# A change to a kernel

A Trainium2 kernel in Tile for eight cores. Each change is traced through the code before it is run; then its result is given, and at the end why.

## The inputs

From the reference program:

~~~python
kernel_name = 'mk_adj_preln_d2_adj_r2_941539'
~~~

The reference program's inputs, by name, type and shape, before any split over the cores:

~~~text
x: bfloat16 [5120, 64]
adj: bfloat16 [5120, 5120]
L0_gnn_W_u: bfloat16 [64, 64]
L0_gnn_diag_u: bfloat16 [2048]
L0_gnn_par_u: bfloat16 [2]
L0_gnn_W_i: bfloat16 [64, 64]
L0_gnn_diag_i: bfloat16 [3072]
L0_gnn_par_i: bfloat16 [2]
L0_gnn_ln_gamma: bfloat16 [64]
L0_gnn_ln_beta: bfloat16 [64]
L1_gnn_W1: bfloat16 [64, 64]
L1_gnn_wih1: bfloat16 [192, 64]
L1_gnn_whh1: bfloat16 [192, 64]
L1_gnn_bih1: bfloat16 [192]
L1_gnn_bhh1: bfloat16 [192]
L1_gnn_W2: bfloat16 [64, 64]
L1_gnn_wih2: bfloat16 [192, 64]
L1_gnn_whh2: bfloat16 [192, 64]
L1_gnn_bih2: bfloat16 [192]
L1_gnn_bhh2: bfloat16 [192]
~~~

## The kernel

This version passes the check below.

~~~python
import concourse.bass as bass
from concourse import mybir
from concourse.masks import make_identity
BF = mybir.dt.bfloat16
F32 = mybir.dt.float32
ACT = mybir.ActivationFunctionType
ALU = mybir.AluOpType
ENG = mybir.EngineType
G8 = [list(range(8))]
EPS = 1e-5
IN_FLIGHT = 3
BLKS = ((0, 1), (2, 3, 4))
NB = (2, 3)
CB = ((0, 128), (128, 320))
POS = {0: 0, 3: 128, 2: 256, 4: 384, 1: 512}
MOV = {(0, 0): (0, 128), (1, 0): (128, 320), (1, 1): (320, 512), (0, 1): (512, 640)}
PIECES = (
    ((0, 0, 128, 0, 0), (1, 0, 128, 1, 0)),
    ((3, 0, 128, 0, 128), (4, 0, 128, 1, 192), (2, 0, 64, 0, 256), (2, 64, 64, 1, 128)),
)
def input_shard_spec():
    c = ("core_a", "core_b", "hbm")
    return {"x": (c, None), "adj": (c, None)}
def bcast_rows(ap, n=128):
    return bass.AP(tensor=ap.tensor, offset=ap.offset, ap=[[0, n]] + list(ap.ap))
def flat(ap):
    return ap.rearrange("p b f -> p (b f)")
def kernel(tc, ins, outs):
    nc = tc.nc
    with tc.sbuf_pool(name="big", bufs=1) as big, tc.sbuf_pool(name="wk", bufs=1) as wk, tc.psum_pool(
        name="ps", bufs=1
    ) as psum:
        buf = {
            nm: [big.tile([128, 8, 64 * NB[c]], BF, name=f"{nm}{c}") for c in range(2)]
            for nm in ("rv", "tall", "h2all", "h1all", "oall")
        }
        with tc.manual_schedule(
            engines={ENG.PE, ENG.DVE, ENG.Activation, ENG.Pool, ENG.SP}
        ), tc.collective(
            replica_groups=G8, shared_outs=[t[:] for ts in buf.values() for t in ts], sems=10
        ) as cc:
            body(tc, nc, ins, outs[0], big, wk, psum, buf, cc)
def body(tc, nc, ins, out, big, wk, psum, buf, cc):
    x, adj = ins["x"], ins["adj"]
    sem = iter(cc.sems)
    def bank(tag, shape, dt=F32, name="pt"):
        return psum.tile(shape, dt, name=name, tag=tag)
    def exchange(dst, src, **kw):
        k = next(sem)
        n = cc.remote_dma_broadcast_einops(dst[:], src, remote_sem=k, **kw)
        cc.wait_inc(k, n, acquire=[dst[:]])
    def mm(o, a, b, start, stop=True):
        nc.tensor.matmul(o, lhsT=a, rhs=b, start=start, stop=stop, skip_group_check=True)
    AG = dict(repeat="R p f -> S p R f")
    def small(dst, src):
        nc.sync.dma_start(out=dst, in_=src)
    zz = wk.tile([128, 512], BF, name="zz")
    nc.vector.memset(zz[:], 0.0)
    epsc = wk.tile([128, 1], F32, name="epsc")
    nc.vector.memset(epsc[:], EPS)
    warm = wk.tile([128, 1], F32, name="warm")
    nc.scalar.activation(warm[:], epsc[:], ACT.Sqrt)
    xo = wk.tile([128, 5, 64], BF, name="xo")
    small(xo[:], x[:, :].rearrange("(b p) f -> p b f", p=128))
    dg = wk.tile([40, 128], BF, name="dg")
    W0 = wk.tile([128, 64], BF, name="W0")
    par = wk.tile([128, 4], BF, name="par")
    gb = wk.tile([128, 2, 64], BF, name="gb")
    brow = wk.tile([12, 2, 64], BF, name="brow")
    wl = [
        (wk.tile([64, 64], BF, name=f"W{l}"), wk.tile([64, 6, 2, 64], BF, name=f"wcat{l}")) for l in range(2)
    ]
    def dup(ap, outer):
        return bass.AP(tensor=ap.tensor, offset=ap.offset, ap=outer + [[0, 2], [1, 64]])
    def gru_small(l):
        jobs = [lambda: small(wl[l][0][:], ins[f"L1_gnn_W{l + 1}"][:, :])]
        for i, nm in enumerate(("wih", "whh")):
            for h in range(2):
                jobs.append(
                    lambda i=i, nm=nm, h=h: small(
                        wl[l][1][:, 3 * i : 3 * i + 3, h, :],
                        ins[f"L1_gnn_{nm}{l + 1}"][:, :].rearrange("(g o) d -> o g d", g=3),
                    )
                )
        for i, nm in enumerate(("bih", "bhh")):
            r = 6 * l + 3 * i
            jobs.append(
                lambda r=r, nm=nm: small(
                    brow[r : r + 3, :, :], dup(ins[f"L1_gnn_{nm}{l + 1}"][:], [[64, 3]])
                )
            )
        return jobs
    after = {
        0: [
            lambda: small(dg[0:16, :], ins["L0_gnn_diag_u"][:].rearrange("(g p) -> g p", p=128)),
            lambda: small(dg[16:40, :], ins["L0_gnn_diag_i"][:].rearrange("(g p) -> g p", p=128)),
            lambda: small(par[:, 0:2], bcast_rows(ins["L0_gnn_par_u"][:])),
            lambda: small(par[:, 2:4], bcast_rows(ins["L0_gnn_par_i"][:])),
        ],
        1: [
            lambda: small(W0[0:64, :], ins["L0_gnn_W_u"][:, :]),
            lambda: small(W0[64:128, :], ins["L0_gnn_W_i"][:, :]),
        ],
        4: [
            lambda: small(gb[:, 0, :], bcast_rows(ins["L0_gnn_ln_gamma"][:])),
            lambda: small(gb[:, 1, :], bcast_rows(ins["L0_gnn_ln_beta"][:])),
        ],
    }
    jobs = gru_small(0) + gru_small(1)
    for i in range(7):
        after[5 + i] = jobs[2 * i : 2 * i + 2]
    L = [[None] * 8 for _ in range(2)]
    adj_dmas = []
    for c in (1, 0):
        w, c0 = 128 * NB[c], 128 * BLKS[c][0]
        for S in range(8):
            t = big.tile([128, 5, w], BF, name=f"L{c}{S}")
            d = nc.sync.dma_start(
                out=t[:], in_=adj[:, 640 * S + c0 : 640 * S + c0 + w].rearrange("(b p) j -> p b j", p=128)
            )
            if len(adj_dmas) >= IN_FLIGHT:
                tc.add_manual_dep(
                    d.ins,
                    adj_dmas[-IN_FLIGHT].ins.name,
                    mybir.DependencyInfo(mybir.DependencyClass.Sync, mybir.DependencyReason.DATA),
                    reason="bound the loads in flight, so that exchanges get through",
                )
            for j in after.get(len(adj_dmas), ()):
                j()
            adj_dmas.append(d)
            L[c][S] = t
    ident = wk.tile([128, 128], BF, name="ident")
    make_identity(nc, ident[:])
    bd = [[wk.tile([128, 3, 128], BF, name=f"bd{l}{i}") for i in range(2)] for l in range(2)]
    for l in range(2):
        for i in range(2):
            nc.gpsimd.memset(bd[l][i][:], 0.0)
    D = wk.tile([128, 40], F32, name="D")
    mk = wk.tile([128, 40], F32, name="mk")
    for hf in range(2):
        sl = slice(64 * hf, 64 * hf + 64)
        nc.vector.memset(mk[sl, 0:16], 1.0 - hf)
        nc.vector.memset(mk[sl, 16:40], 1.0 * hf)
    pid = nc.vector.partition_id()
    def spin(o, n, start=True):
        for _ in range(n):
            nc.tensor.matmul(o, lhsT=zz[:, 0:128], rhs=zz[:, 0 : o.shape[-1]], start=start, stop=True, skip_group_check=True)
    dum0 = bank("p0", [128, 512], name="dum")
    spin(dum0[:], 8)
    def ln_stats(src, nm, n):
        st = wk.tile([128, n, 6], F32, name=f"st{nm}")
        mv = wk.tile([128, n, 2], F32, name=f"mv{nm}")
        rstd = wk.tile([128, n], F32, name=f"rstd{nm}")
        for b in range(n):
            nc.vector.bn_stats(out=st[:, b, :], in_=src[:, b, :])
        for b in range(n):
            nc.vector.bn_aggr(out=mv[:, b, :], in_=st[:, b, :])
        nc.scalar.activation(rstd[:], mv[:, :, 1], ACT.Sqrt, bias=epsc[:])
        return mv, rstd, wk.tile([128, n, 64], F32, name=f"xc{nm}")
    def ln_relu(src, nm, n, out, between=None):
        mv, rstd, u = ln_stats(src, nm, n)
        nc.vector.tensor_tensor(u[:], src[:], mv[:, :, 0:1].to_broadcast([128, n, 64]), ALU.subtract)
        if between:
            between()
        nc.vector.reciprocal(rstd[:], rstd[:])
        nc.vector.scalar_tensor_tensor(
            out, u[:], 0.0, rstd[:].unsqueeze(2).to_broadcast([128, n, 64]), ALU.max, ALU.mult
        )
        return rstd
    P = [big.tile([128, 8, 64 * NB[c]], BF, name=f"P{c}") for c in range(2)]
    AT = [[None] * 5 for _ in range(8)]
    cnt = [0, 0]
    def transposes(c, S, act):
        for i, b in enumerate(BLKS[c]):
            at = big.tile([128, 640], BF, name=f"AT{S}_{b}")
            pT = bank(f"T{cnt[0] % 3}", [128, 640], BF, name="pT")
            cnt[0] += 1
            for k in range(5):
                nc.tensor.transpose(
                    pT[:, POS[k] : POS[k] + 128], in_=L[c][S][:, k, 128 * i : 128 * i + 128], identity=ident[:]
                )
            if act[i]:
                nc.scalar.copy(at[:], pT[:])
            else:
                nc.vector.tensor_copy(at[:], pT[:])
            AT[S][b] = at
    def pass1(c, Ss):
        n = NB[c]
        tp = bank(f"t{cnt[1] % 2}", [128, len(Ss), n, 64], name="tp")
        cnt[1] += 1
        for s, S in enumerate(Ss):
            for i in range(n):
                for k in range(5):
                    mm(
                        tp[:, s, i, :],
                        L[c][S][:, k, 128 * i : 128 * i + 128],
                        e[:, k, :],
                        start=(s == 0 and i == 0 and k == 0),
                        stop=(k == 4),
                    )
        nc.vector.tensor_copy(P[c][:, Ss[0] : Ss[0] + len(Ss), :], tp[:].rearrange("p s b f -> p s (b f)"))
    def a2a(c):
        exchange(buf["rv"][c], P[c][:], rearrange="R p S f -> S p R f")
    def t_gather(c, tm):
        exchange(buf["tall"][c], tm[:], **AG)
    def tsum(c):
        ts = bank("p0", [128, 64 * NB[c]], name="tsum")
        for R in range(8):
            mm(ts[:], ident[:], buf["rv"][c][:, R, :], start=(R == 0), stop=(R == 7))
        tm = wk.tile([128, 64 * NB[c]], BF, name=f"tm{c}")
        nc.vector.tensor_copy(tm[:], ts[:])
        t_gather(c, tm)
    def tsum_pool(c):
        w, rv = 64 * NB[c], buf["rv"][c]
        a = wk.tile([128, 4, w], F32, name="tsa")
        tm = wk.tile([128, w], BF, name=f"tm{c}")
        nc.gpsimd.tensor_tensor(a[:], rv[:, 0:4, :], rv[:, 4:8, :], ALU.add)
        nc.gpsimd.tensor_tensor(a[:, 0:2, :], a[:, 0:2, :], a[:, 2:4, :], ALU.add)
        nc.gpsimd.tensor_tensor(tm[:], a[:, 0, :], a[:, 1, :], ALU.add)
        t_gather(c, tm)
    dgp = bank("hA", [128, 40], BF, name="dgp")
    nc.tensor.transpose(dgp[:], in_=dg[:], identity=ident[0:40, 0:40])
    pp = wk.tile([128, 2], F32, name="pp")
    sd = wk.tile([128, 5], F32, name="sd")
    mo = wk.tile([128, 5], F32, name="mo")
    hd = wk.tile([128, 5, 2, 64], BF, name="hd")
    h = hd[:, :, 0, :]
    ln_relu(xo, "x", 5, h, lambda: nc.vector.tensor_copy(mo[:], mk[:, bass.ds(pid * 5, 5)]))
    nc.vector.tensor_copy(hd[:, :, 1, :], h)
    parv = par[:].rearrange("p (a b) -> p a b", b=2)
    nc.vector.tensor_tensor(pp[:], parv[:, :, 0], parv[:, :, 1], ALU.mult)
    transposes(1, 0, (1, 1, 1))
    hTp0 = bank("hB", [128, 5, 128], BF, name="hTp0")
    for b in range(5):
        nc.tensor.transpose(hTp0[:, b, :], in_=hd[:, b].rearrange("p v f -> p (v f)"), identity=ident[:])
    hT0 = wk.tile([128, 5, 128], BF, name="hT0")
    nc.vector.tensor_tensor(hT0[:], hTp0[:], mo[:].unsqueeze(2).to_broadcast([128, 5, 128]), ALU.mult)
    nc.vector.tensor_scalar(D[:, 0:16], dgp[:, 0:16], pp[:, 0:1], None, ALU.mult)
    nc.vector.tensor_scalar(D[:, 16:40], dgp[:, 16:40], pp[:, 1:2], None, ALU.mult)
    nc.vector.tensor_copy(sd[:], D[:, bass.ds(pid * 5, 5)])
    transposes(1, 1, (1, 1, 1))
    ep = bank("hA", [128, 5, 64], name="ep")
    for b in range(5):
        mm(ep[:, b, :], hT0[:, b, :], W0[:], start=(b == 0))
    e = wk.tile([128, 5, 64], BF, name="e")
    for b in range(5):
        nc.vector.scalar_tensor_tensor(e[:, b, :], ep[:, b, :], sd[:, b : b + 1], h[:, b, :], ALU.mult, ALU.add)
    base = wk.tile([128, 5, 64], F32, name="base")
    nc.gpsimd.tensor_tensor(base[:], xo[:], h, ALU.add)
    nc.gpsimd.tensor_tensor(base[:], base[:], gb[:, 1:2, :].to_broadcast([128, 5, 64]), ALU.add)
    gru = []
    bst = wk.tile([128, 12], F32, name="bst")
    def prep1(l):
        W, wcat = wl[l]
        wTp = bank("p0", [128, 8, 64], BF, name="wTp")
        for g in range(6):
            nc.tensor.transpose(
                wTp[:, g, :], in_=wcat[:, g].rearrange("p a b -> p (a b)"), identity=ident[0:64, 0:64]
            )
        nc.tensor.transpose(wTp[0:64, 6, :], in_=W[:], identity=ident[0:64, 0:64])
        WT = wk.tile([64, 2, 64], BF, name=f"WT{l}")
        nc.scalar.copy(WT[:], wTp[0:64, 6:7, :].to_broadcast([64, 2, 64]))
        wiT = wk.tile([64, 192], BF, name=f"wiT{l}")
        nc.scalar.copy(wiT[:], wTp[0:64, 0:3, :].rearrange("p g o -> p (g o)"))
        for hf in range(2):
            sl = slice(64 * hf, 64 * hf + 64)
            nc.scalar.copy(bd[l][1][sl, :, sl], wTp[sl, 3:6, :])
        return WT, wiT
    def prep2(l, WT, wiT):
        bdi, bdh = bd[l]
        Wcp = bank("T2", [128, 3, 64], name="Wcp")
        mm(Wcp[:].rearrange("p g o -> p (g o)"), WT[:].rearrange("p a b -> p (a b)"), wiT[:], start=True)
        for hf in range(2):
            sl = slice(64 * hf, 64 * hf + 64)
            nc.scalar.copy(bdi[sl, :, sl], Wcp[sl, :, :])
    def prep_bias():
        bp = bank("p0", [128, 12], BF, name="bp")
        nc.tensor.transpose(bp[:], in_=brow[:].rearrange("p a b -> p (a b)"), identity=ident[0:12, 0:12])
        nc.scalar.copy(bst[:], bp[:])
        for l in range(2):
            bs = wk.tile([128, 5], F32, name=f"bs{l}")
            o = 6 * l
            nc.gpsimd.tensor_tensor(bs[:, 0:1], bst[:, o : o + 1], bst[:, o + 3 : o + 4], ALU.add)
            nc.gpsimd.tensor_tensor(bs[:, 2:3], bst[:, o + 1 : o + 2], bst[:, o + 4 : o + 5], ALU.add)
            nc.gpsimd.tensor_scalar(bs[:, 1:2], bs[:, 2:3], -1.0, None, ALU.mult)
            nc.gpsimd.tensor_copy(bs[:, 3:4], bst[:, o + 2 : o + 3])
            nc.gpsimd.tensor_copy(bs[:, 4:5], bst[:, o + 5 : o + 6])
            gru.append((bd[l][0], bd[l][1], bs))
    transposes(1, 2, (1, 0, 1))
    pass1(1, (0, 1))
    transposes(1, 3, (0, 1, 0))
    pass1(1, (2, 3))
    transposes(1, 4, (1, 0, 1))
    pass1(1, (4, 5))
    transposes(1, 5, (0, 1, 0))
    pass1(1, (6,))
    pass1(1, (7,))
    a2a(1)
    transposes(1, 6, (1, 0, 1))
    transposes(1, 7, (0, 1, 0))
    transposes(0, 0, (1, 0))
    pass1(0, (0, 1))
    tsum_pool(1)
    transposes(0, 1, (1, 0))
    transposes(0, 2, (1, 0))
    pass1(0, (2, 3))
    transposes(0, 3, (1, 0))
    prep_bias()
    pass1(0, (4, 5))
    transposes(0, 4, (1, 0))
    pass1(0, (6,))
    pass1(0, (7,))
    a2a(0)
    for S in (5, 6, 7):
        transposes(0, S, (1, 0))
    tall = buf["tall"]
    hh = [bank(f"h{'AB'[c]}", [128, NB[c], 64], name=f"hh{c}") for c in range(2)]
    def pass2(cin, co, first, last):
        for ko, k in enumerate(BLKS[co]):
            for S in range(8):
                for i, b in enumerate(BLKS[cin]):
                    mm(
                        hh[co][:, ko, :],
                        AT[S][b][:, POS[k] : POS[k] + 128],
                        tall[cin][:, S, 64 * i : 64 * i + 64],
                        start=(first and S == 0 and i == 0 and ko == 0),
                        stop=(last and S == 7 and b == BLKS[cin][-1]),
                    )
    tsum(0)
    pass2(1, 0, True, False)
    pass2(0, 0, False, True)
    pass2(1, 1, True, False)
    pass2(0, 1, False, True)
    x1 = [wk.tile([128, NB[c], 64], F32, name=f"x1{c}") for c in range(2)]
    hT = wk.tile([128, 320], BF, name="hT")
    h2 = [wk.tile([128, NB[c], 64], BF, name=f"h2{c}") for c in range(2)]
    for c in range(2):
        n, b0 = NB[c], BLKS[c][0]
        mv, rstd, u = ln_stats(hh[c], f"g{c}", n)
        for b in range(n):
            nc.vector.scalar_tensor_tensor(
                u[:, b, :], hh[c][:, b, :], mv[:, b, 0:1], gb[:, 0, :], ALU.subtract, ALU.mult
            )
        nc.vector.reciprocal(rstd[:], rstd[:])
        for b in range(n):
            nc.vector.scalar_tensor_tensor(
                x1[c][:, b, :], u[:, b, :], rstd[:, b : b + 1], base[:, b0 + b, :], ALU.mult, ALU.add
            )
        if c == 1:
            w0 = prep1(0)
        rs2 = ln_relu(x1[c], f"y{c}", n, h2[c][:])
        exchange(buf["h2all"][c], flat(h2[c][:]), **AG)
    nc.scalar.activation(warm[:], rs2[:, 0:1], ACT.Sigmoid)
    ov = out[:, :].rearrange("(s b p) f -> p s b f", p=128, b=5)
    hall = buf["h2all"]
    W = [CB[c][1] - CB[c][0] for c in range(2)]
    for l in range(2):
        bdi, bdh, bs = gru[l]
        hTn = wk.tile([128, 320], BF, name="hTn") if l == 0 else None
        sp = [bank(("hA", "hB")[c], [128, W[c]], name=f"sp{c}") for c in range(2)]
        def agg(cin, co, S, i, b):
            for hf in range(2):
                m0, m1 = MOV[co, hf]
                mm(
                    sp[co][64 * hf : 64 * hf + 64, :],
                    hall[cin][:, S, 64 * i : 64 * i + 64],
                    AT[S][b][:, m0:m1],
                    start=(cin == 0 and S == 0 and i == 0),
                    stop=(cin == 1 and S == 7 and i == NB[1] - 1),
                )
        for S in range(8):
            for i, b in enumerate(BLKS[0]):
                for co in range(2):
                    agg(0, co, S, i, b)
        if l == 0:
            hTp = bank("T2", [128, 320], name="hTp")
            for c in range(2):
                for b, p0, w, hf, c0 in PIECES[c]:
                    mm(
                        hTp[64 * hf : 64 * hf + 64, c0 : c0 + w],
                        h2[c][:, b - BLKS[c][0], :],
                        ident[:, p0 : p0 + w],
                        start=(c == 0),
                    )
            nc.vector.tensor_copy(hT[:], hTp[:])
        if l == 0:
            prep2(0, *w0)
            w1 = prep1(1)
        rz = [bank(("T0", "T1")[c], [128, 2, W[c]], name=f"rz{c}") for c in range(2)]
        nn = [bank(("t0", "t1")[c], [128, 2, W[c]], name=f"nn{c}") for c in range(2)]
        def gh(c):
            cs = slice(*CB[c])
            for g, (d, i) in enumerate(((rz, 0), (rz, 1), (nn, 0))):
                mm(d[c][:, i, :], bdh[:, g, :], hT[:, cs], start=(i == 0), stop=False)
        def gi(c, copy):
            sT = wk.tile([128, W[c]], BF, name=f"sT{l}{c}")
            copy(sT[:], sp[c][:])
            for g, (d, i) in enumerate(((rz, 0), (rz, 1), (nn, 1))):
                mm(d[c][:, i, :], bdi[:, g, :], sT[:], start=False)
        def gates(c):
            cs, w, v = slice(*CB[c]), W[c], f"{l}{c}"
            r = wk.tile([128, w], BF, name="r" + v)
            nc.scalar.activation(r[:], rz[c][:, 0, :], ACT.Sigmoid, bias=bs[:, 0:1])
            q = wk.tile([128, w], F32, name="q" + v)
            nc.vector.scalar_tensor_tensor(q[:], nn[c][:, 0, :], bs[:, 4:5], r[:], ALU.add, ALU.mult)
            nc.vector.tensor_tensor(q[:], q[:], nn[c][:, 1, :], ALU.add)
            z = wk.tile([128, w], BF, name="z" + v)
            nc.scalar.activation(z[:], rz[c][:, 1, :], ACT.Sigmoid, bias=bs[:, 2:3])
            omz = wk.tile([128, w], BF, name="omz" + v)
            nc.scalar.activation(omz[:], rz[c][:, 1, :], ACT.Sigmoid, bias=bs[:, 1:2], scale=-1.0)
            nt = wk.tile([128, w], BF, name="n" + v)
            nc.scalar.activation(nt[:], q[:], ACT.Tanh, bias=bs[:, 3:4])
            zh = wk.tile([128, w], BF, name="zh" + v)
            nc.vector.tensor_tensor(zh[:], z[:], hT[:, cs], ALU.mult)
            no = wk.tile([128, w], BF, name="no" + v)
            nc.vector.tensor_tensor(no[:], nt[:], omz[:], ALU.mult)
            return zh, no
        def to_rows(c, nat, src, k):
            for pi, (b, p0, pw, hf, c0) in enumerate(PIECES[c]):
                mm(
                    nat[p0 : p0 + pw, b - BLKS[c][0], :],
                    src[:, c0 - CB[c][0] : c0 - CB[c][0] + pw],
                    ident[:, 64 * hf : 64 * hf + 64],
                    start=(k == 0 and pi == 0),
                    stop=(k == 1),
                )
        def finish(c, nat, zh, no):
            cs, n = slice(*CB[c]), NB[c]
            if l == 0:
                h1 = wk.tile([128, n, 64], BF, name=f"h1{c}")
                nc.vector.tensor_relu(h1[:], nat[:])
                exchange(buf["h1all"][c], flat(h1[:]), **AG)
            else:
                o = wk.tile([128, n, 64], BF, name=f"o{c}")
                nc.vector.scalar_tensor_tensor(o[:], nat[:], 0.0, x1[c][:], ALU.max, ALU.add)
                oall = buf["oall"][c]
                exchange(oall, flat(o[:]), **AG)
                for i, b in enumerate(BLKS[c]):
                    nc.sync.dma_start(out=ov[:, :, b], in_=oall[:, :, 64 * i : 64 * i + 64])
        gh(0)
        gh(1)
        fi, se = (0, 1) if l == 0 else (1, 0)
        jb = [(S, i, b) for S in range(8) for i, b in enumerate(BLKS[1])]
        for t in jb:
            agg(1, fi, *t)
        for t in jb[:8]:
            agg(1, se, *t)
        gi(fi, nc.vector.tensor_copy)
        zh0, no0 = gates(fi)
        nat0 = bank("p0", [128, NB[fi], 64], name="nat")
        for t in jb[8:20]:
            agg(1, se, *t)
        to_rows(fi, nat0, zh0, 0)
        for t in jb[20:]:
            agg(1, se, *t)
        to_rows(fi, nat0, no0, 1)
        finish(fi, nat0, zh0, no0)
        gi(se, nc.scalar.copy)
        zh1, no1 = gates(se)
        if l == 0:
            prep2(1, *w1)
        nat1 = bank("T2", [128, NB[se], 64], name="nat")
        to_rows(se, nat1, zh1, 0)
        to_rows(se, nat1, no1, 1)
        finish(se, nat1, zh1, no1)
        if l == 0:
            for c, zh, no in ((fi, zh0, no0), (se, zh1, no1)):
                cs = slice(*CB[c])
                nc.vector.tensor_tensor(hTn[:, cs], zh[:], no[:], ALU.add)
                nc.vector.tensor_relu(hTn[:, cs], hTn[:, cs])
            hT, hall = hTn, buf["h1all"]
~~~

## The check

Each version is built for the chip and then run in the instruction-level simulator with its race detector on. The run must end, and the outputs must be finite and agree with the reference within bounds. A version can fail by a data race, a semaphore race, a deadlock, NaN or inf, wrong values, a read of memory that it has not written, or a refusal by the build. The simulator fills memory that was never written with NaN and refuses most reads of bytes that still belong to an earlier tile. Tile gives a tile its slot at its first write; tiles of one tag take their slots in the order in which the code first writes them, while other ready work may be reordered; a deadlock over slots is found when the kernel is built.

## Change 1, to the kernel above

~~~diff
--- before.py
+++ after.py
@@ -12,11 +12,11 @@
 BLKS = ((0, 1), (2, 3, 4))
 NB = (2, 3)
 CB = ((0, 128), (128, 320))
-POS = {0: 0, 3: 128, 2: 256, 4: 384, 1: 512}
+POS = {0: 0, 2: 128, 3: 256, 4: 384, 1: 512}
 MOV = {(0, 0): (0, 128), (1, 0): (128, 320), (1, 1): (320, 512), (0, 1): (512, 640)}
 PIECES = (
     ((0, 0, 128, 0, 0), (1, 0, 128, 1, 0)),
-    ((3, 0, 128, 0, 128), (4, 0, 128, 1, 192), (2, 0, 64, 0, 256), (2, 64, 64, 1, 128)),
+    ((2, 0, 128, 0, 128), (4, 0, 128, 1, 192), (3, 0, 64, 0, 256), (3, 64, 64, 1, 128)),
 )
 def input_shard_spec():
     c = ("core_a", "core_b", "hbm")
@@ -52,6 +52,13 @@
     def mm(o, a, b, start, stop=True):
         nc.tensor.matmul(o, lhsT=a, rhs=b, start=start, stop=stop, skip_group_check=True)
     AG = dict(repeat="R p f -> S p R f")
+    def after_ins(i, earlier):
+        tc.add_manual_dep(
+            i.ins,
+            earlier.ins.name,
+            mybir.DependencyInfo(mybir.DependencyClass.Sync, mybir.DependencyReason.DATA),
+            reason="order of the transfers",
+        )
     def small(dst, src):
         nc.sync.dma_start(out=dst, in_=src)
     zz = wk.tile([128, 512], BF, name="zz")
@@ -106,9 +113,7 @@
             lambda: small(gb[:, 1, :], bcast_rows(ins["L0_gnn_ln_beta"][:])),
         ],
     }
-    jobs = gru_small(0) + gru_small(1)
-    for i in range(7):
-        after[5 + i] = jobs[2 * i : 2 * i + 2]
+    after[15] = gru_small(0) + gru_small(1)
     L = [[None] * 8 for _ in range(2)]
     adj_dmas = []
     for c in (1, 0):
@@ -119,12 +124,7 @@
                 out=t[:], in_=adj[:, 640 * S + c0 : 640 * S + c0 + w].rearrange("(b p) j -> p b j", p=128)
             )
             if len(adj_dmas) >= IN_FLIGHT:
-                tc.add_manual_dep(
-                    d.ins,
-                    adj_dmas[-IN_FLIGHT].ins.name,
-                    mybir.DependencyInfo(mybir.DependencyClass.Sync, mybir.DependencyReason.DATA),
-                    reason="bound the loads in flight, so that exchanges get through",
-                )
+                after_ins(d, adj_dmas[-IN_FLIGHT])
             for j in after.get(len(adj_dmas), ()):
                 j()
             adj_dmas.append(d)
@@ -216,7 +216,8 @@
         tm = wk.tile([128, w], BF, name=f"tm{c}")
         nc.gpsimd.tensor_tensor(a[:], rv[:, 0:4, :], rv[:, 4:8, :], ALU.add)
         nc.gpsimd.tensor_tensor(a[:, 0:2, :], a[:, 0:2, :], a[:, 2:4, :], ALU.add)
-        nc.gpsimd.tensor_tensor(tm[:], a[:, 0, :], a[:, 1, :], ALU.add)
+        d = nc.gpsimd.tensor_tensor(tm[:], a[:, 0, :], a[:, 1, :], ALU.add)
+        after_ins(d, adj_dmas[-2])
         t_gather(c, tm)
     dgp = bank("hA", [128, 40], BF, name="dgp")
     nc.tensor.transpose(dgp[:], in_=dg[:], identity=ident[0:40, 0:40])
@@ -274,7 +275,7 @@
             sl = slice(64 * hf, 64 * hf + 64)
             nc.scalar.copy(bdi[sl, :, sl], Wcp[sl, :, :])
     def prep_bias():
-        bp = bank("p0", [128, 12], BF, name="bp")
+        bp = bank("T2", [128, 12], BF, name="bp")
         nc.tensor.transpose(bp[:], in_=brow[:].rearrange("p a b -> p (a b)"), identity=ident[0:12, 0:12])
         nc.scalar.copy(bst[:], bp[:])
         for l in range(2):
@@ -305,25 +306,28 @@
     transposes(0, 2, (1, 0))
     pass1(0, (2, 3))
     transposes(0, 3, (1, 0))
-    prep_bias()
     pass1(0, (4, 5))
     transposes(0, 4, (1, 0))
     pass1(0, (6,))
+    transposes(0, 5, (1, 0))
     pass1(0, (7,))
     a2a(0)
-    for S in (5, 6, 7):
+    for S in (6, 7):
         transposes(0, S, (1, 0))
     tall = buf["tall"]
-    hh = [bank(f"h{'AB'[c]}", [128, NB[c], 64], name=f"hh{c}") for c in range(2)]
+    hA = bank("hA", [128, 2, 64], name="hh")
+    hh = {0: hA[:, 0, :], 1: hA[:, 1, :]}
+    for b, tag in ((2, "t0"), (3, "t1"), (4, "hB")):
+        hh[b] = bank(tag, [128, 64], name="hh")[:]
     def pass2(cin, co, first, last):
-        for ko, k in enumerate(BLKS[co]):
+        for k in BLKS[co]:
             for S in range(8):
                 for i, b in enumerate(BLKS[cin]):
                     mm(
-                        hh[co][:, ko, :],
+                        hh[k],
                         AT[S][b][:, POS[k] : POS[k] + 128],
                         tall[cin][:, S, 64 * i : 64 * i + 64],
-                        start=(first and S == 0 and i == 0 and ko == 0),
+                        start=(first and S == 0 and i == 0 and k != 1),
                         stop=(last and S == 7 and b == BLKS[cin][-1]),
                     )
     tsum(0)
@@ -336,136 +340,211 @@
     h2 = [wk.tile([128, NB[c], 64], BF, name=f"h2{c}") for c in range(2)]
     for c in range(2):
         n, b0 = NB[c], BLKS[c][0]
-        mv, rstd, u = ln_stats(hh[c], f"g{c}", n)
+        st = wk.tile([128, n, 6], F32, name=f"stg{c}")
+        mv = wk.tile([128, n, 2], F32, name=f"mvg{c}")
+        rstd = wk.tile([128, n], F32, name=f"rstdg{c}")
+        u = wk.tile([128, n, 64], F32, name=f"ug{c}")
+        def center(b):
+            nc.vector.scalar_tensor_tensor(
+                u[:, b, :], hh[b0 + b], mv[:, b, 0:1], gb[:, 0, :], ALU.subtract, ALU.mult
+            )
         for b in range(n):
-            nc.vector.scalar_tensor_tensor(
-                u[:, b, :], hh[c][:, b, :], mv[:, b, 0:1], gb[:, 0, :], ALU.subtract, ALU.mult
-            )
+            nc.vector.bn_stats(out=st[:, b, :], in_=hh[b0 + b])
+            nc.vector.bn_aggr(out=mv[:, b, :], in_=st[:, b, :])
+            if b < n - 1:
+                center(b)
+        nc.scalar.activation(rstd[:], mv[:, :, 1], ACT.Sqrt, bias=epsc[:])
+        center(n - 1)
         nc.vector.reciprocal(rstd[:], rstd[:])
         for b in range(n):
             nc.vector.scalar_tensor_tensor(
                 x1[c][:, b, :], u[:, b, :], rstd[:, b : b + 1], base[:, b0 + b, :], ALU.mult, ALU.add
             )
         if c == 1:
+            prep_bias()
             w0 = prep1(0)
         rs2 = ln_relu(x1[c], f"y{c}", n, h2[c][:])
         exchange(buf["h2all"][c], flat(h2[c][:]), **AG)
     nc.scalar.activation(warm[:], rs2[:, 0:1], ACT.Sigmoid)
-    ov = out[:, :].rearrange("(s b p) f -> p s b f", p=128, b=5)
-    hall = buf["h2all"]
     W = [CB[c][1] - CB[c][0] for c in range(2)]
-    for l in range(2):
+    hall = (buf["h2all"], buf["h1all"])
+    hTs = (hT, wk.tile([128, 320], BF, name="hTn"))
+    x1d = [nc.dram_tensor(f"x1d{c}", [128 * NB[c], 64], F32)[:, :] for c in range(2)]
+    x1p = [wk.tile([128, NB[c], 64], F32, name=f"x1p{c}") for c in range(2)]
+    class Layer:
+        pass
+    def layer(l):
+        y = Layer()
         bdi, bdh, bs = gru[l]
-        hTn = wk.tile([128, 320], BF, name="hTn") if l == 0 else None
-        sp = [bank(("hA", "hB")[c], [128, W[c]], name=f"sp{c}") for c in range(2)]
+        y.sp = [bank(("T0", "T1")[c], [128, W[c]], name=f"sp{c}") for c in range(2)]
         def agg(cin, co, S, i, b):
             for hf in range(2):
                 m0, m1 = MOV[co, hf]
                 mm(
-                    sp[co][64 * hf : 64 * hf + 64, :],
-                    hall[cin][:, S, 64 * i : 64 * i + 64],
+                    y.sp[co][64 * hf : 64 * hf + 64, :],
+                    hall[l][cin][:, S, 64 * i : 64 * i + 64],
                     AT[S][b][:, m0:m1],
                     start=(cin == 0 and S == 0 and i == 0),
                     stop=(cin == 1 and S == 7 and i == NB[1] - 1),
                 )
-        for S in range(8):
-            for i, b in enumerate(BLKS[0]):
-                for co in range(2):
-                    agg(0, co, S, i, b)
-        if l == 0:
-            hTp = bank("T2", [128, 320], name="hTp")
-            for c in range(2):
-                for b, p0, w, hf, c0 in PIECES[c]:
-                    mm(
-                        hTp[64 * hf : 64 * hf + 64, c0 : c0 + w],
-                        h2[c][:, b - BLKS[c][0], :],
-                        ident[:, p0 : p0 + w],
-                        start=(c == 0),
-                    )
-            nc.vector.tensor_copy(hT[:], hTp[:])
-        if l == 0:
-            prep2(0, *w0)
-            w1 = prep1(1)
-        rz = [bank(("T0", "T1")[c], [128, 2, W[c]], name=f"rz{c}") for c in range(2)]
-        nn = [bank(("t0", "t1")[c], [128, 2, W[c]], name=f"nn{c}") for c in range(2)]
+        y.agg = agg
+        def psum():
+            y.rz = [bank(("hA", "hB")[c], [128, 2, W[c]], name=f"rz{c}") for c in range(2)]
+            y.nn = [bank(("t0", "t1")[c], [128, 2, W[c]], name=f"nn{c}") for c in range(2)]
         def gh(c):
             cs = slice(*CB[c])
-            for g, (d, i) in enumerate(((rz, 0), (rz, 1), (nn, 0))):
-                mm(d[c][:, i, :], bdh[:, g, :], hT[:, cs], start=(i == 0), stop=False)
+            for g, (d, i) in enumerate(((y.rz, 0), (y.rz, 1), (y.nn, 0))):
+                mm(d[c][:, i, :], bdh[:, g, :], hTs[l][:, cs], start=(i == 0), stop=False)
         def gi(c, copy):
             sT = wk.tile([128, W[c]], BF, name=f"sT{l}{c}")
-            copy(sT[:], sp[c][:])
-            for g, (d, i) in enumerate(((rz, 0), (rz, 1), (nn, 1))):
+            y.last = copy(sT[:], y.sp[c][:])
+            for g, (d, i) in enumerate(((y.rz, 0), (y.rz, 1), (y.nn, 1))):
                 mm(d[c][:, i, :], bdi[:, g, :], sT[:], start=False)
-        def gates(c):
-            cs, w, v = slice(*CB[c]), W[c], f"{l}{c}"
-            r = wk.tile([128, w], BF, name="r" + v)
-            nc.scalar.activation(r[:], rz[c][:, 0, :], ACT.Sigmoid, bias=bs[:, 0:1])
-            q = wk.tile([128, w], F32, name="q" + v)
-            nc.vector.scalar_tensor_tensor(q[:], nn[c][:, 0, :], bs[:, 4:5], r[:], ALU.add, ALU.mult)
-            nc.vector.tensor_tensor(q[:], q[:], nn[c][:, 1, :], ALU.add)
-            z = wk.tile([128, w], BF, name="z" + v)
-            nc.scalar.activation(z[:], rz[c][:, 1, :], ACT.Sigmoid, bias=bs[:, 2:3])
-            omz = wk.tile([128, w], BF, name="omz" + v)
-            nc.scalar.activation(omz[:], rz[c][:, 1, :], ACT.Sigmoid, bias=bs[:, 1:2], scale=-1.0)
-            nt = wk.tile([128, w], BF, name="n" + v)
-            nc.scalar.activation(nt[:], q[:], ACT.Tanh, bias=bs[:, 3:4])
-            zh = wk.tile([128, w], BF, name="zh" + v)
-            nc.vector.tensor_tensor(zh[:], z[:], hT[:, cs], ALU.mult)
-            no = wk.tile([128, w], BF, name="no" + v)
-            nc.vector.tensor_tensor(no[:], nt[:], omz[:], ALU.mult)
-            return zh, no
-        def to_rows(c, nat, src, k):
-            for pi, (b, p0, pw, hf, c0) in enumerate(PIECES[c]):
+        y.psum, y.gh, y.gi = psum, gh, gi
+        T = {}
+        for c in range(2):
+            for nm, dt in (("r", BF), ("q", F32), ("z", BF), ("omz", BF), ("n", BF), ("zh", BF), ("no", BF)):
+                T[nm, c] = wk.tile([128, W[c]], dt, name=f"{nm}{l}{c}")
+        def sig(c):
+            nc.scalar.activation(T["r", c][:], y.rz[c][:, 0, :], ACT.Sigmoid, bias=bs[:, 0:1])
+            nc.scalar.activation(T["z", c][:], y.rz[c][:, 1, :], ACT.Sigmoid, bias=bs[:, 2:3])
+            nc.scalar.activation(T["omz", c][:], y.rz[c][:, 1, :], ACT.Sigmoid, bias=bs[:, 1:2], scale=-1.0)
+        def q(c):
+            t = T["q", c]
+            nc.vector.scalar_tensor_tensor(t[:], y.nn[c][:, 0, :], bs[:, 4:5], T["r", c][:], ALU.add, ALU.mult)
+            nc.vector.tensor_tensor(t[:], t[:], y.nn[c][:, 1, :], ALU.add)
+        def tanh(c):
+            nc.scalar.activation(T["n", c][:], T["q", c][:], ACT.Tanh, bias=bs[:, 3:4])
+        def zh(c):
+            nc.vector.tensor_tensor(T["zh", c][:], T["z", c][:], hTs[l][:, slice(*CB[c])], ALU.mult)
+        def no(c):
+            nc.vector.tensor_tensor(T["no", c][:], T["n", c][:], T["omz", c][:], ALU.mult)
+        y.sig, y.q, y.tanh, y.zh, y.no = sig, q, tanh, zh, no
+        y.T = T
+        def to_rows(c, nat, k):
+            src, c00 = T[("zh", "no")[k], c], CB[c][0]
+            if l == 0:
+                pieces = [
+                    (b - BLKS[c][0], p0, pw, hf, slice(c0 - c00, c0 - c00 + pw)) for b, p0, pw, hf, c0 in PIECES[c]
+                ]
+            else:
+                n = NB[c]
+                pieces = [
+                    (b, 64 * hf, 64, hf, slice(b, b + 63 * n + 1, n)) for b in range(n) for hf in range(2)
+                ]
+            for pi, (b, p0, pw, hf, cs) in enumerate(pieces):
                 mm(
-                    nat[p0 : p0 + pw, b - BLKS[c][0], :],
-                    src[:, c0 - CB[c][0] : c0 - CB[c][0] + pw],
+                    nat[p0 : p0 + pw, b, :],
+                    src[:, cs],
                     ident[:, 64 * hf : 64 * hf + 64],
-                    start=(k == 0 and pi == 0),
+                    start=(k == 0 and pi <= l),
                     stop=(k == 1),
                 )
-        def finish(c, nat, zh, no):
-            cs, n = slice(*CB[c]), NB[c]
-            if l == 0:
-                h1 = wk.tile([128, n, 64], BF, name=f"h1{c}")
-                nc.vector.tensor_relu(h1[:], nat[:])
-                exchange(buf["h1all"][c], flat(h1[:]), **AG)
-            else:
-                o = wk.tile([128, n, 64], BF, name=f"o{c}")
-                nc.vector.scalar_tensor_tensor(o[:], nat[:], 0.0, x1[c][:], ALU.max, ALU.add)
-                oall = buf["oall"][c]
-                exchange(oall, flat(o[:]), **AG)
-                for i, b in enumerate(BLKS[c]):
-                    nc.sync.dma_start(out=ov[:, :, b], in_=oall[:, :, 64 * i : 64 * i + 64])
-        gh(0)
-        gh(1)
-        fi, se = (0, 1) if l == 0 else (1, 0)
-        jb = [(S, i, b) for S in range(8) for i, b in enumerate(BLKS[1])]
-        for t in jb:
-            agg(1, fi, *t)
-        for t in jb[:8]:
-            agg(1, se, *t)
-        gi(fi, nc.vector.tensor_copy)
-        zh0, no0 = gates(fi)
-        nat0 = bank("p0", [128, NB[fi], 64], name="nat")
-        for t in jb[8:20]:
-            agg(1, se, *t)
-        to_rows(fi, nat0, zh0, 0)
-        for t in jb[20:]:
-            agg(1, se, *t)
-        to_rows(fi, nat0, no0, 1)
-        finish(fi, nat0, zh0, no0)
-        gi(se, nc.scalar.copy)
-        zh1, no1 = gates(se)
-        if l == 0:
-            prep2(1, *w1)
-        nat1 = bank("T2", [128, NB[se], 64], name="nat")
-        to_rows(se, nat1, zh1, 0)
-        to_rows(se, nat1, no1, 1)
-        finish(se, nat1, zh1, no1)
-        if l == 0:
-            for c, zh, no in ((fi, zh0, no0), (se, zh1, no1)):
-                cs = slice(*CB[c])
-                nc.vector.tensor_tensor(hTn[:, cs], zh[:], no[:], ALU.add)
-                nc.vector.tensor_relu(hTn[:, cs], hTn[:, cs])
-            hT, hall = hTn, buf["h1all"]
+        y.to_rows = to_rows
+        return y
+    JA = [(S, i, b) for S in range(8) for i, b in enumerate(BLKS[0])]
+    JB = [(S, i, b) for S in range(8) for i, b in enumerate(BLKS[1])]
+    def a_in(y, lo, hi):
+        for t in JA[lo:hi]:
+            for co in range(2):
+                y.agg(0, co, *t)
+    def b_in(y, co, lo, hi):
+        for t in JB[lo:hi]:
+            y.agg(1, co, *t)
+    def h1_out(c, nat):
+        h1 = wk.tile([128, NB[c], 64], BF, name=f"h1{c}")
+        nc.vector.tensor_relu(h1[:], nat[:])
+        exchange(buf["h1all"][c], flat(h1[:]), **AG)
+    def o_out(c, nat):
+        o = wk.tile([128, NB[c], 64], BF, name=f"o{c}")
+        nc.vector.scalar_tensor_tensor(o[:], nat[:], 0.0, x1p[c][:], ALU.max, ALU.add)
+        oall = buf["oall"][c]
+        exchange(oall, flat(o[:]), **AG)
+        n, b0 = NB[c], BLKS[c][0]
+        ov = out[:, :].rearrange("(s r) f -> s r f", s=8)[:, 128 * b0 : 128 * (b0 + n), :]
+        nc.sync.dma_start(out=ov.rearrange("s (p b) f -> p s (b f)", b=n), in_=oall[:])
+    def nat_bank(c, tag):
+        return bank(tag, [128, NB[c], 64], name="nat")
+    y = layer(0)
+    a_in(y, 0, 8)
+    prep2(0, *w0)
+    a_in(y, 8, 16)
+    hTp = bank("T2", [128, 320], name="hTp")
+    for c in range(2):
+        for b, p0, w, hf, c0 in PIECES[c]:
+            mm(
+                hTp[64 * hf : 64 * hf + 64, c0 : c0 + w],
+                h2[c][:, b - BLKS[c][0], :],
+                ident[:, p0 : p0 + w],
+                start=(c == 0),
+            )
+    nc.vector.tensor_copy(hT[:], hTp[:])
+    w1 = prep1(1)
+    y.psum()
+    y.gh(0)
+    y.gh(1)
+    b_in(y, 0, 0, 24)
+    b_in(y, 1, 0, 4)
+    y.gi(0, nc.vector.tensor_copy)
+    for c in range(2):
+        st = nc.sync.dma_start(out=x1d[c].rearrange("(b p) f -> p b f", p=128), in_=x1[c][:])
+        after_ins(st, y.last)
+        ld = nc.sync.dma_start(out=x1p[c][:], in_=x1d[c].rearrange("(p b) f -> p b f", b=NB[c]))
+        after_ins(ld, st)
+    y.sig(0)
+    y.q(0)
+    y.tanh(0)
+    y.zh(0)
+    y.no(0)
+    nat0 = nat_bank(0, "p0")
+    b_in(y, 1, 4, 18)
+    y.to_rows(0, nat0, 0)
+    b_in(y, 1, 18, 24)
+    y.to_rows(0, nat0, 1)
+    h1_out(0, nat0)
+    y.gi(1, nc.scalar.copy)
+    y.sig(1)
+    y.q(1)
+    y.tanh(1)
+    y.zh(1)
+    y.no(1)
+    prep2(1, *w1)
+    nat1 = nat_bank(1, "T2")
+    y2 = layer(1)
+    a_in(y2, 0, 4)
+    y.to_rows(1, nat1, 0)
+    a_in(y2, 4, 6)
+    y.to_rows(1, nat1, 1)
+    h1_out(1, nat1)
+    for c in range(2):
+        cs = slice(*CB[c])
+        nc.vector.tensor_tensor(hTs[1][:, cs], y.T["zh", c][:], y.T["no", c][:], ALU.add)
+        nc.vector.tensor_relu(hTs[1][:, cs], hTs[1][:, cs])
+    y = y2
+    a_in(y, 6, 16)
+    y.psum()
+    y.gh(0)
+    y.gh(1)
+    b_in(y, 1, 0, 24)
+    b_in(y, 0, 0, 5)
+    y.gi(1, nc.vector.tensor_copy)
+    y.sig(1)
+    y.q(1)
+    y.zh(1)
+    b_in(y, 0, 5, 24)
+    y.gi(0, nc.scalar.copy)
+    y.tanh(1)
+    y.no(1)
+    y.sig(0)
+    nat1 = nat_bank(1, "p0")
+    y.to_rows(1, nat1, 0)
+    y.to_rows(1, nat1, 1)
+    y.q(0)
+    o_out(1, nat1)
+    y.tanh(0)
+    y.zh(0)
+    y.no(0)
+    nat0 = nat_bank(0, "T2")
+    y.to_rows(0, nat0, 0)
+    y.to_rows(0, nat0, 1)
+    o_out(0, nat0)
~~~

### Trace

1. Hunks in order.
 - `POS` and `PIECES`: blocks 2 and 3 swap places in the `AT` columns and in the `hT` pieces.
 - `after_ins`: wraps the manual dependency. `after[15]` now takes all 14 GRU loads.
 - `tsum_pool`: its last Pool add waits for `adj_dmas[-2]`.
 - `prep_bias`: its bank moves from `p0` to `T2`, and its call moves to the LN loop at c == 1.
 - `transposes(0, 5)` moves before the last `pass1`.
 - `hh`: hA holds blocks 0 and 1; t0, t1 and hB hold 2, 3 and 4. The `start` term becomes `k != 1`.
 - LN: the centering is interleaved with the statistics.
 - GRU: becomes `layer(l)`. `sp` moves to T0/T1 and `rz` to hA/hB. `x1` goes through DRAM `x1d` into `x1p`. Layer 1 uses strided `to_rows` and a new output layout.

2. Column order. `AT` now holds block 0 at 0, 2 at 128, 3 at 256, 4 at 384 and 1 at 512. `MOV[(1, 0)]` = 128..320 is block 2 and the first half of 3; `MOV[(1, 1)]` = 320..512 is the second half of 3 and all of 4. `PIECES[1]` puts block 2 at half 0 columns 128..255, block 3's first 64 at 256..319, block 3's last 64 at half 1 columns 128..191, and block 4 at 192..319. The two agree. `pass2` looks up `POS[k]`, so it follows as well.

3. Loads. `after.get(15)` is met at the last trip, when `len(adj_dmas)` is 15, so all 14 jobs run. Their first readers are `prep_bias`, `prep1(0)` and `prep1(1)`, later in the code and through tracked tiles. Could the Pool wait close a cycle? Load 14 waits for load 11 by the IN_FLIGHT chain. Every `L` tile has its own name, and no printed line makes a load up to 14 wait on `tsum_pool`'s result. No cycle.

4. `pass2` flags. The bits are the question: hA takes two groups. With `first`, k=0, S=0, i=0 starts and clears the whole bank; all of k=0's matmuls follow. Then k=1 has no start, finds its 64 columns clear and overwrites. That is the idiom of the Trainium skill's PSUM page: `first_mm` only on the first matmul issued in a bank × quadrant, disjoint columns. Blocks 2, 3 and 4 each start in their own bank. `pass2(0, ...)` only adds.
 `bn_stats` of block 0 reads hA while PE could still be writing block 1. Both are one tile in one bank, and Tile serializes two engines in a bank within a tensor. For c=1 the blocks lie in different banks.

5. LN. For n=3: stats and aggr of block 0, center(0), block 1 and center(1), block 2, Sqrt over all of `mv[:, :, 1]`, then center(2). Every column of `mv` and `u` is written before its read. `center` is called in the trip that defines it, so `u`, `mv` and `b0` are current. One PSUM operand per instruction.

6. Slots, one buffer per tag. Could a new tile's first write precede an old tile's last access?
 - T2: last pT, bp, Wcp(0), hTp, Wcp(1), nat1, then layer 1's nat0. Each is copied out before the next is written; `h1_out(1, nat1)` comes long before the last.
 - p0: dum, tsum, wTp, wTp, nat0, layer 1's nat1. In order.
 - T0/T1: last pT, sp of layer 0, sp of layer 1. `a_in(y2, 0, 4)` is written after `y.gi(0)` and `y.gi(1)` have read the old ones.
 - hA/hB: dgp and ep, or hTp0, then hh, rz, rz. The second `y.psum()` follows `y.sig(1)` and all gi matmuls of layer 0.
 - t0/t1: tp, hh, nn, nn. `y.q(1)` of layer 0 precedes the second nn.
 Eight tags in all, one bank each: rz for c=1 is 2·192·4 = 1536 bytes. No cycle.

7. Names. `def psum()` inside `layer` is local there; `bank` keeps the pool from `body`. `agg` uses the layer's own `y`, so rebinding the outer `y` is harmless. `y.T` in the `hTs[1]` loop is read before `y = y2`. `gru[0]` and `gru[1]` exist since `prep_bias()` ran in the c == 1 trip.

8. Loop coverage. Layer 0: `a_in` 0..8, 8..16; `b_in` co=0 0..24; co=1 0..4, 4..18, 18..24. Layer 1: `a_in` 0..4, 4..6, 6..16; co=1 0..24; co=0 0..5, 5..24. Each of 16 and 24 is hit once, all before the matching `gi`. `agg` starts both halves, which are separate quadrants, at the first cin=0 matmul.
 `gh`: rz row 0 starts and row 1 finds clear bits; nn row 0 starts and nn row 1 is first written in `gi`, overwriting. `prep2(0)` and `prep2(1)` fill `bd[l][0]` before the `gi` that reads it.

9. Cross-core wait. `a_in(y2, 0, 4)` sits on PE before `y.to_rows(1, nat1, 0)`. It needs `h1all[0]` from every core. That needs only `h1_out(0, nat0)`, whose matmuls all precede it. `a_in` uses cin=0 only, so `h1all[1]` is not needed yet. No cycle. Exchanges: 2 a2a, 2 t, 2 h2, 2 h1, 2 o = 10, equal to `sems=10`.

10. Layer 1 rows. `slice(b, b + 63 * n + 1, n)`: n=3, b=2 gives 2, 5, ..., 191: 64 columns within 192. n=2, b=1 ends at 127. Row 64·hf + j, slot b takes column j·n + b of half hf. The relative node is 64·n·hf + j·n + b = p·n + b. By step 2 half 0 for c=1 is nodes 256..447 and half 1 is 448..639, so order is natural. For c=0 the halves are blocks 0 and 1.
 Start for `pi <= l`: pi=0 clears quadrants 0 and 1, pi=1 clears 2 and 3; later b find clear bits. In layer 0 the first piece spans 128 partitions, enough alone.

11. `x1p`. The store writes row b·128 + p from `x1[c]`; the load takes row p·n + b to `x1p[p, b]`, the layout of step 10. The suspicion is the DRAM round trip: the Trainium skill's DMA page says one queue does not order a read after a write. `after_ins(ld, st)` gives a Sync dependency, so the load waits for the store's completion. `x1` is a tracked tile, and `y.last` is an earlier DVE copy. `o_out` reads `x1p` through a tracked tile.

12. Output. `ov` takes rows 128·b0 .. 128·(b0+n) of each 640-row shard, with p outer and b inner; (b f) is contiguous and equals the 64·n elements of `oall`. c=0 covers 0..255, c=1 covers 256..639. No overlap, no gap. New SBUF is mainly `x1p`, 1280 bytes a partition: small.

13. Weighing. No step left a fault. The riskiest new access is the `x1d` read, closed by `after_ins(ld, st)`; next is the strided `to_rows`, closed by the `POS` order. The forecast is that the version runs to the end with correct values.

Verdict before the run: it passes the check (chance of passing: 84 in 100).

### Result

The version passed the check.

## Why change 1 passed

A near version read memory that it had not written, or went out of bounds:

~~~text
concourse.bass_interp.WorkerFailure: Worker process crashed during simulation: 1 (exit code 1), 2 (exit code 1), 3 (exit code 1), 4 (exit code 1), 5 (exit code 1), 6 (exit code 1), 7 (exit code 1), 8 (exit code 1)
Worker 1 raised RuntimeError: Attempt to read data for psum tensor nat_1622 (id: 80) accessed memory that's potentially conflicting with
- nat_1332 (line 47, id: 71)
(The other workers' errors are in this exception's `raised`, and on stderr.)
~~~

From that version to this one:

~~~diff
--- before.py
+++ after.py
@@ -438,5 +438,5 @@
                     src[:, cs],
                     ident[:, 64 * hf : 64 * hf + 64],
-                    start=(k == 0 and pi == 0),
+                    start=(k == 0 and pi <= l),
                     stop=(k == 1),
                 )
~~~

Layer 1's `to_rows` writes `nat` in 64-partition pieces: `(b, 64 * hf, 64, hf, ...)`. Piece 0 covers partitions 0 to 63, piece 1 covers 64 to 127, both in slot b = 0. The bank reuses a tag (`p0` or `T2`), so its upper quadrants still carry bits and data from an earlier tile.

The deciding rule is on the Trainium skill's PSUM page: a `first_mm` matmul clears the bits of its bank only on the 32-partition quadrants it writes. With `pi == 0` alone, quadrants 2 and 3 are never cleared for the new tile, and piece 1 would add to what the earlier tile left. `pi <= l` makes pieces 0 and 1 both start when l is 1. The second start touches other quadrants, so it does not clear the first's bits; pieces for b = 1 and 2 then overwrite disjoint columns. In layer 0, piece 0 spans 128 partitions and one start is enough.

The near version differs only in this term. Its message says that a read for `nat_1622` conflicts with `nat_1332`, an earlier `nat`. At l = 0 the terms `pi <= l` and `pi == 0` are the same, so only layer 1 differs: `nat_1622` is a layer 1 tile over the layer 0 tile of the same tag, read as an accumulation into uncleared quadrants. On a chip that would likely mean stale sums, with no error; not run.

The trace in hindsight. The forecast was right. Step 10 decided it: "pi=0 clears quadrants 0 and 1, pi=1 clears 2 and 3", which is exactly what the near version lacked. Step 13 ranked the `x1d` read first as riskiest and said the strided `to_rows` was "closed by the `POS` order"; the order of nodes is closed there, but the accumulation is closed by `pi <= l`.

Step 6 stands: the tags number eight (T0, T1, T2, t0, t1, p0, hA, hB), one bank each, and its list for T2 omits nothing. No number fails the recount: 16 and 24 jobs, 10 exchanges, 1536 bytes. The pass settles the slot order when the kernel is built, and the `x1d` round trip in the simulator only.

To carry over. When a PSUM output is split into pieces on different partitions, check that a start flag reaches every 32-partition quadrant of a reused bank, once per quadrant and before any accumulation there.
